# A change to a kernel

A Trainium2 kernel in raw Bass. Each change is traced through the code before it is run; then its result is given, and at the end why.

## The inputs

From the reference program:

~~~python
kernel_name = 'mk_gnn_preln_d4_gnn_r16_90c6fb'
~~~

The reference program's inputs, by name, type and shape:

~~~text
x: float32 [3125, 64]
src: int32 [100000]
dst: int32 [100000]
edge_attr_32: float32 [100000, 32]
edge_attr_64: float32 [100000, 64]
L0_gnn_Wq: float32 [3, 64, 64]
L0_gnn_bq: float32 [3, 64]
L0_gnn_Wk: float32 [3, 64, 64]
L0_gnn_bk: float32 [3, 64]
L0_gnn_Wv: float32 [3, 64, 64]
L0_gnn_bv: float32 [3, 64]
L0_gnn_We: float32 [3, 64, 64]
L0_gnn_Ws: float32 [3, 64, 64]
L0_gnn_bs: float32 [3, 64]
L0_gnn_ln_gamma: float32 [2, 64]
L0_gnn_ln_beta: float32 [2, 64]
L2_gnn_weight: float32 [96, 64]
L2_gnn_bias: float32 [64]
L3_gnn_W: float32 [64, 64]
L3_gnn_attn_l: float32 [64]
L3_gnn_attn_r: float32 [64]
L3_gnn_bias: float32 [64]
~~~

## The kernel

This version passes the check below. Parts that the changes do not touch are left out, as marked.

~~~python
import concourse.bass as bass
from concourse import mybir
from contextlib import ExitStack, contextmanager
N, E, D, D32, L = 3125, 100000, 64, 32, 3
P = 128
NB = (N + P - 1) // P
NP = NB * P
BT = 2
NG = -(-E // (BT * P))
T = NG + NB - 1
WIN_BATCHES = [45] * 8 + [30, 15, 10]
NC = 784
# ... lines 13 to 25 left out
NBAT = sum(WIN_BATCHES)
# ... lines 27 to 30 left out
WMAX = max(WIN_N)
QN = -(-P // BT) * BT
R_SLOTS = 110
RBAT = R_SLOTS // BT
RW = 162
# ... lines 36 to 45 stand in the diff
assert sum(ADJ_N) == T4 and NBAT == T and NB % 5 == 0 and WIN_T0[8] == 8 * WMAX
f32, i32, u16, bf16 = mybir.dt.float32, mybir.dt.int32, mybir.dt.uint16, mybir.dt.bfloat16
ALU = mybir.AluOpType
ACT = mybir.ActivationFunctionType
AX = mybir.AxisListType
ET = mybir.EngineType
class Steps:
    def __init__(self, eng, sem):
        self.eng, self.sem, self.base, self.n = eng, sem, 0, 0
# ... lines 55 to 66 left out
def phase(nc, names):
    with ExitStack() as c:
        sems = {n: c.enter_context(nc.semaphore(n)) for n in names.split()}
        with nc.Block() as block:
            yield block, sems
        nums = sorted(s.num for s in sems.values())
        at = [k for k in range(len(nums)) if not k or nums[k] != nums[k - 1] + 1] + [len(nums)]
        for k in range(len(at) - 1):
            nc.gpsimd.sem_clear(range(nums[at[k]], nums[at[k + 1] - 1] + 1))
        nc.all_engine_barrier()
def word_value(nc, eng, row, at):
    return word_values(nc, eng, row, at, 1)[0]
def word_values(nc, eng, row, at, n):
    return nc.values_load_multi_w_load_instructions(
        row[0:1, at:at + n], engines=[eng], min_val=0, max_val=(1 << 24) - 1,
        skip_runtime_bounds_check_because="the words hold fields of 24 bits together")[1]
def field(nc, word, at, bits, top):
    v = (word >> at) & ((1 << bits) - 1) if at else word & ((1 << bits) - 1)
    return nc.s_assert_within(v, 0, top, skip_runtime_bounds_check_because="the fields hold groups, blocks and windows of slots, in range for any edges")
def share(n, k, of):
    return range(n * k // of, n * (k + 1) // of)
def adjacency_slots(l, j):
    light, last = 196, NBAT - 4
    weigh = lambda k: 36 * min(k, light) + 100 * max(0, k - light) if l < 2 else k
    return share_weighed(ADJ_N[l], weigh(min(j, last)), weigh(min(j + 1, last)), weigh(last))
# ... lines 92 to 100 stand in the diff
        return o
def build(nc, a, out):
    x_d, src_d, dst_d, at_d = a["x"], a["src"], a["dst"], a["attr"]
    xt_t = nc.dram_tensor("node_table", (NP, D), f32).ap()
    xl_t = nc.dram_tensor("last_node_table", (NP, D + 2), f32).ap()
# ... lines 106 to 110 left out
    with ctx:
        sb = lambda n, s, d: ctx.enter_context(nc.sbuf_tensor(n, s, d))
        LOW, HIGH = NB * NP // 2, 8400
        arena = sb("arena", [P, LOW + HIGH], f32)
        adj3 = arena[:, 0:LOW].bitcast(bf16).rearrange("p (s n) -> p s n", n=NP)
# ... lines 116 to 118 left out
        identf = sb("identf", [P, P], f32)
# ... lines 120 to 123 left out
        ps = ctx.enter_context(nc.psum_tensor("ps", [P, 8 * 512], f32))
# ... lines 125 to 127 left out
        def V(off, *shape, dt=f32, parts=P):
            n = 1
            for s in shape:
                n *= s
            words = n if dt in (f32, i32) else (n + 1) // 2
            v = arena[0:parts, off:off + words]
            if dt != f32:
                v = v.bitcast(dt)
            if n % 2 and dt not in (f32, i32):
                v = v[:, 0:n]
            if len(shape) == 2:
                v = v.rearrange("p (a b) -> p a b", b=shape[1])
            if len(shape) == 3:
                v = v.rearrange("p (a b c) -> p a b c", b=shape[1], c=shape[2])
            return v
        def A(off, *shape, dt=f32, parts=P):
            return V(LOW + off, *shape, dt=dt, parts=parts)
        R = A(1625, NB, D)
        mem = Words(0, LOW + 1625)
        high = Words(LOW + 3225, LOW + HIGH)
        KEY4 = V(high.take(T4 * G4), T4, G4)
        LO4 = V(high.take(T4 * G4 // 2), T4, G4, dt=u16)
        iota1 = V(high.take(IW // 2), IW, dt=u16)
        w4 = high.take(T4)
# ... lines 152 to 167 left out
        WU = [V(mem.take(UW), UW) for _ in range(L)]
# ... lines 169 to 171 left out
        SLO = V(mem.take(NC // 2), NC, dt=u16)
        SHI = V(mem.take(NC // 2), NC, dt=u16)
        DEG = V(mem.take(NB), NB)
        H = V(mem.take(NB * (D + 2)), NB, D + 2)
        ONES = V(mem.take(P), P)
# ... lines 177 to 182 stand in the diff
                    out=RING[:, t % R_SLOTS, XO:XO + n], out_offset=None, in_=table[:, :],
                    in_offset=bass.IndirectOffsetOnAxis(ap=IDX[:, t:t + 1], axis=0)).then_inc(got[i % RBAT], 16)
        bc = lambda v, n=D: v.unsqueeze(2).to_broadcast([v.shape[0], v.shape[1], n])
        def cols(w):
            o = WIN_T0[w]
# ... lines 188 to 192 left out
        def norm_dve(dve, st, s, X, Y, call=1, tmp=A(5200, NB, D), stat=A(3225 + 1920, 2, NB)):
# ... lines 194 to 197 left out
            st.link(dve.tensor_tensor(tmp, Y, Y, ALU.mult))
            st.link(dve.tensor_reduce(ST2, tmp, AX.X, ALU.add))
            dve.tensor_scalar(ST2, ST2, 1.0 / D, EPS, ALU.mult, ALU.add).then_inc(s["var"], 1)
            dve.wait_ge(s["std"], call)
            st.link(dve.reciprocal(ST1, ST2))
            st.link(dve.tensor_tensor(Y, Y, bc(ST1), ALU.mult))
# ... lines 204 to 211 stand in the diff
            FS4 = V(tmp.take(NG4), NG4)
            CIO = V(tmp.take(max(NG, NG4)), max(NG, NG4))
            JK = V(tmp.take(NG), NG)
            QROW = V(tmp.take(QN), QN, parts=1)
            QP = V(tmp.take(1), 1)
            SLI = V(tmp.take(NC), NC, dt=i32)
            TC, TC4 = V(tmp.take(NWIN), NWIN), V(tmp.take(NQ), NQ)
            CNT, CNT4 = V(tmp.take(NWIN), NWIN), V(tmp.take(NQ), NQ)
            GI, GI4 = V(tmp.take(NWIN), NWIN, dt=i32), V(tmp.take(NQ), NQ, dt=i32)
            LO, LOW4 = V(tmp.take(NWIN), NWIN), V(tmp.take(NQ), NQ)
            TB = V(tmp.take(NWIN), NWIN)
            DG = V(tmp.take(NWIN * P), NWIN, P, dt=i32)
            DF = V(tmp.take(NWIN * P), NWIN, P)
            DZ = V(tmp.take(NWIN * P), NWIN, P)
            DB = V(tmp.take(NWIN * P // 2), NWIN, P, dt=bf16)
            D4 = V(tmp.take(NQ * G4 * P), NQ, G4 * P, dt=i32)
            S4 = V(tmp.take(NQ * G4 * P), NQ, G4 * P, dt=i32)
            H4 = V(tmp.take(NQ * G4 * P), NQ, G4 * P, dt=i32)
            r4, k4 = tmp.take(max(NQ * G4 * P, NB * D)), tmp.take(max(NQ * G4 * P, NB * D))
            R4, K4 = V(r4, NQ, G4 * P), V(k4, NQ, G4 * P)
            X0, XT = V(r4, NB, D), V(k4, NB, D)
            FR, LR = V(tmp.take(ROWS), ROWS, parts=1), V(tmp.take(ROWS), ROWS, parts=1)
            WH = V(tmp.take(ROWS), ROWS, parts=1)
            TR = V(tmp.take(IW), IW, parts=1)
            CI, BI, QI, RI, FI, FQ = [V(tmp.take(n), n, dt=i32, parts=1) for n in (T, T, T, 2 * NREG, T4, NG)]
            SRT = V(tmp.take(NC), NC, dt=i32)
            PK = V(tmp.take(NWW * ADJ_WIN), NWW * ADJ_WIN, parts=1)
# ... lines 239 to 244 stand in the diff
                sp.dma_start(F4, a["first_dst4"].rearrange("(o n) -> o n", o=1).to_broadcast([P, NG4])).then_inc(s["ldd"], 16)
                sp.dma_start(X0, blk(x_d)).then_inc(s["ldx"], 16)
                sp.dma_start(IDX, a["src_t"]).then_inc(s["lds"], 16)
                sp.dma_start(MQ[0:D], a["w_edge_key"]).then_inc(s["ldw"], 16)
                sp.dma_start(WQT[0:D], a["w_query_t"]).then_inc(s["ldw"], 16)
                for l in range(L):
                    sp.dma_start(WU[l][0:D + 1, AB:UW], a["w_skip"][l]).then_inc(s["ldw"], 16)
                sp.dma_start(WVE, a["w_edge_value"]).then_inc(s["ldw"], 16)
                sp.dma_start(BV, a["L0_gnn_bv"].rearrange("(o l) n -> o l n", o=1).to_broadcast([P, L, D])).then_inc(s["ldw"], 16)
                for q, n in ((0, "ln_gamma"), (1, "ln_beta")):
                    sp.dma_start(GB[:, :, q, :], a["L0_gnn_" + n].rearrange("(o l) n -> o l n", o=1).to_broadcast([P, L - 1, D]))\
                        .then_inc(s["ldw"], 16)
                sp.wait_ge(s["h"], 1)
                sp.dma_start(blk(xt_t), H[:, :, 0:D]).then_inc(s["xs"], 16)
                sp.wait_ge(s["c1"], 1)
                for to, fr in ((ring_row[:, 0:2 * NREG], RI[:, 0:2 * NREG]), (brow[:, 0:NREG], BI[:, 0:NREG]), (flag_row[:, 0:NFL], FI[:, 0:NFL]),
                               (free_row[:, 0:NG], FQ)):
                    sp.dma_start(to, fr).then_inc(s["wr"], 16)
                sp.wait_ge(s["row"], 1)
                sp.dma_start(row_t[0:WIN_T0[8], :].rearrange("(w p) e -> p w e", w=8), DB[0:WMAX, 0:8]).then_inc(s["wr"], 16)
                for w in range(8, NWIN):
                    sp.dma_start(row_t[WIN_T0[w]:WIN_T0[w] + WIN_N[w], :], DB[0:WIN_N[w], w]).then_inc(s["wr"], 16)
                sp.wait_ge(s["ldw"], 16 * 9)
                sp.wait_ge(s["wr"], 16 * 8)
            @block.gpsimd
            def _(pool):
# ... lines 271 to 273 left out
                iota(CIO, [[1, max(NG, NG4)]], 0, 0).then_inc(s["cio"], 1)
                iota(TC[:, 0:8], [[WMAX, 8]], 0, 1).then_inc(s["cio"], 1)
                for w in range(8, NWIN):
                    iota(TC[:, w:w + 1], [[1, 1]], WIN_T0[w], 1).then_inc(s["cio"], 1)
                iota(TC4, [[Q4, NQ]], 0, 1).then_inc(s["cio"], 1)
                iota(QROW, [[0, QN // BT], [1, BT]], 0, 0).then_inc(s["cio"], 1)
                pool.memset(ONES, 1.0).then_inc(s["cio"], 1)
                pool.memset(DG, 0).then_inc(s["ms"], 1)
                pool.memset(D4, 0).then_inc(s["ms"], 1)
                pool.memset(S4, 0).then_inc(s["ms"], 1)
                pool.memset(identf[:, :], 0.0).then_inc(s["ms"], 1)
                pool.memset(identz[:, :], 0.0).then_inc(s["ms"], 1)
                pool.wait_ge(s["ms"], 5)
                for m in (identf[:, :], identb):
                    pool.affine_select(out=m, in_=m, compare_op=ALU.not_equal, fill=1.0, base=0,
                                       pattern=[[-1, P]], channel_multiplier=1).then_inc(s["cst"], 1)
                iota(iota1, [[1, IW]], 1, 0).then_inc(s["cst"], 1)
                iota(iota0, [[1, P]], 0, 0).then_inc(s["cst"], 1)
                iota(pid1, [[1, 1]], 1, 1).then_inc(s["cst"], 1)
                pool.wait_ge(s["gi"], 1)
# ... lines 294 to 297 left out
                pool.wait_ge(s["gi"], 2)
# ... lines 299 to 303 left out
                pool.wait_ge(s["lds"], 16)
                pool.wait_ge(s["xs"], 16)
                for i in range(EARLY):
                    gather(pool, i, xt_t, D)
            @block.scalar
            def _(act):
                act.wait_ge(s["mm"], 1)
                act.wait_ge(s["cst"], 5)
                for l in range(L):
# ... lines 313 to 318 stand in the diff
                pe.matmul(ps[:, 1024:1025], QROW[:, 0:P], ONES[0:1, 0:1], start=True, stop=True).then_inc(s["qp"], 1)
                pe.wait_ge(s["ldw"], 16 * 9)
                for l in range(L):
                    ins = pe.matmul(ps[0:D + 1, 3584 + l * AB:3584 + (l + 1) * AB], WQT[0:D, l], MQ[0:D, l], start=True, stop=True)
                ins.then_inc(s["mm"], 1)
                pe.wait_ge(s["cst"], 5)
                pe.wait_ge(s["cnt"], 2)
                for w in range(NWIN):
                    n = WIN_N[w]
                    pe.matmul(ps[0:1, cols(w):cols(w) + n], CNT[0:n, w:w + 1], identf[0:n, 0:n], start=True, stop=True)
                pe.wait_ge(s["mc"], 1)
                for w in range(NQ):
# ... lines 331 to 336 stand in the diff
                        n, o = WIN_N[w], 1536 + 1024 * q + cols(w)
                        ins = pe.matmul(ps[0:1, o:o + n], DF[0:n, w, e:e + 1], identf[0:n, 0:n], start=True, stop=True)
                ins.then_inc(s["p2"], 1)
                pe.wait_ge(s["c1"], 1)
                pe.wait_ge(s["c3"], 1)
                for w in range(NWIN):
# ... lines 343 to 348 stand in the diff
                        o = keys_at(q, w)
                        for j in range(G4):
                            ins = pe.transpose(ps[:, o + j * Q4:o + (j + 1) * Q4], fr[0:Q4, w, j * P:(j + 1) * P], identf[0:Q4, 0:Q4])
                        ins.then_inc(s["ktr"], 1)
            @block.vector
            def _(dve):
                st = Steps(dve, s["st"])
# ... lines 356 to 369 left out
                dve.wait_ge(s["ldd"], 32)
                dve.wait_ge(s["cio"], 8)
# ... lines 372 to 378 left out
                dve.sem_inc(s["cnt"], 1)
                dve.wait_ge(s["qp"], 1)
# ... lines 381 to 384 left out
                ins.then_inc(s["gi"], 1)
# ... lines 386 to 390 left out
                dve.sem_inc(s["cnt"], 1)
                dve.tensor_copy(GI4[0:Q4], CNT4[0:Q4]).then_inc(s["gi"], 1)
                dve.wait_ge(s["ldx"], 16)
                dve.memset(H[:, :, D:D + 2], 1.0)
                norm_dve(dve, st, s, X0, H[:, :, 0:D], tmp=XT, stat=STAT)
                st.link(dve.tensor_scalar(H[:, :, 0:D], H[:, :, 0:D], 0.0, None, ALU.max))
                dve.sem_inc(s["h"], 1)
                dve.wait_ge(s["lds"], 16)
# ... lines 399 to 417 left out
                dve.wait_ge(s["p1"], 1)
                dve.wait_ge(s["mc"], 1)
# ... lines 420 to 444 left out
                dve.sem_inc(s["c1"], 1)
                dve.wait_ge(rec, 16 * NWIN)
                st.link(dve.tensor_copy(DF, DG))
                dve.sem_inc(s["c2"], 1)
# ... lines 449 to 455 left out
                dve.sem_inc(s["c3"], 1)
                st.link(dve.tensor_copy(DB, DZ))
                dve.sem_inc(s["row"], 1)
# ... lines 459 to 464 left out
                st.link(ins)
                sbke = V(SBKE, NWIN * (3 * P + 2), dt=bf16)
                st.link(dve.tensor_scalar(sbke, sbke, -BIG, None, ALU.mult))
                dve.wait_ge(s["p2"], 1)
                for k, o, n in ((0, 0, WIN_T0[5]), (512, WIN_T0[5], ROWS - WIN_T0[5])):
                    dve.tensor_copy(FR[:, o:o + n], ps[0:1, 1536 + k:1536 + k + n])
                    ins = dve.tensor_copy(LR[:, o:o + n], ps[0:1, 2560 + k:2560 + k + n])
                st.link(ins)
                st.link(dve.tensor_tensor(WH, FR, LR, ALU.not_equal))
                st.link(dve.memset(LKS, 1.0))
                st.link(dve.tensor_tensor(LKS[:, 1:ROWS], FR[:, 1:], LR[:, 0:ROWS - 1], ALU.not_equal))
                st.link(dve.tensor_tensor(CFD, WH, LKS[:, 0:ROWS], ALU.add))
                st.link(dve.tensor_tensor(CBD[:, 0:ROWS], WH, LKS[:, 1:ROWS + 1], ALU.add))
                for v in (CFD, CBD[:, 0:ROWS], LKS):
                    ins = dve.tensor_scalar(v, v, -BIG, None, ALU.mult)
                st.link(ins)
                dve.wait_ge(s["p3"], 1)
# ... lines 482 to 496 left out
                dve.sem_inc(s["key"], 1)
                for q, to in enumerate((LO4, KEY4)):
                    for w in range(NQ):
                        dve.wait_ge(s["ktr"], (NQ * q + w) // 2 * 2 + 2)
# ... lines 501 to 503 left out
        def conv(l):
            last, hist = l == L - 1, l < 2
            CW = AB + D32 if last else AB
            table, XG = (xl_t, D + 2) if last else (xt_t, D)
# ... lines 508 to 526 stand in the diff
            EX = V(m.take(P), P)
            CFX = [V(m.take(WMAX + 1), WMAX + 1, parts=1) for _ in range(2)]
            CBX = V(m.take(WMAX + 1), WMAX + 1, parts=1)
            FG = [V(m.take(WMAX), WMAX, parts=1) for _ in range(2)]
            DL = V(m.take(2), 2, parts=1)
            FC = V(m.take(2), 2)
            RS = V(m.take(1), 1)
            OHL = [V(m.take(P), 2, P, dt=bf16) for _ in range(2)]
            OHH = [V(m.take(NB + 1), 2, NB + 1, dt=bf16) for _ in range(2)]
            RD, IND = V(m.take(NB), NB), V(m.take(NB), NB)
            SS = [V(m.take(10), 2, 5) for _ in range(2)]
            BI = V(m.take(5 * D), 5, D)
            UPS = [ps[:, 512 * k:512 * k + BT * AB] for k in range(2)]
            BPS = [ps[:, 1024 + 512 * k:1024 + 512 * k + CW] for k in range(2)]
            small = Words(3072, 3584)
# ... lines 542 to 562 left out
            names = " ".join(f"eld{k}" for k in range(LOADS))
            names += " free landed rwl0 rwl1 st ast pst ht hc up uc sq oht pu pr woh bmm add oh hm turned scanned ends chained spread rescale shifted expd pturned weights"
            names += " ah am acp kst nd skb at atc no yd hn xst deg root var std"
            with phase(nc, names) as (block, s):
                eld = [s[f"eld{k}"] for k in range(LOADS)]
                rwl = [s[f"rwl{k}"] for k in range(2)]
                @block.gpsimd
                def _(pool):
                    st = Steps(pool, s["pst"])
                    for i in range(EARLY if l == 0 else 0, NG):
                        if i >= RBAT:
# ... lines 574 to 580 stand in the diff
                        st.link(pool.tensor_tensor(SK[:, b], SK[:, b], BI, ALU.add))
                        pool.sem_inc(s["skb"], 1)
                @block.sync
                def _(sp):
                    def report(i):
                        sp.wait_ge(got[i % RBAT], 16 * BT * (l * len(range(i % RBAT, NG, RBAT)) + i // RBAT + 1))
                        sp.wait_ge(eld[i % LOADS], 16 * (i // LOADS + 1))
                        sp.sem_inc(s["landed"], 1)
                    for i in range(NG):
                        if i >= RBAT:
                            sp.wait_ge(s["bmm"], word_value(nc, ET.SP, free_row, i - RBAT + 1) & 1023)
                            sp.sem_inc(s["free"], 1)
                        r = (BT * i) % R_SLOTS
                        sp.dma_start(RING[:, r:r + BT, 0:XO], at_v[i]).then_inc(eld[i % LOADS], 16)
                        if i >= LAG:
                            report(i - LAG)
                    for i in range(NG - LAG, NG):
                        report(i)
                    if not last:
                        to, n = (xl_t, D + 2) if l == 1 else (xt_t, D)
                        for i in range(5):
                            sp.wait_ge(s["hn"], i + 1)
                            sp.dma_start(blk(to)[:, 5 * i:5 * i + 5], H[:, 5 * i:5 * i + 5, 0:n]).then_inc(s["xst"], 16)
                        sp.wait_ge(s["xst"], 80)
                @block.scalar
                def _(act):
                    st = Steps(act, s["ast"])
# ... lines 608 to 618 stand in the diff
                    def one_hot_rows(j):
                        r = j // 5
                        act.wait_ge(rwl[r % 2], 16 * (r // 2 + 1))
                        if j >= 6:
                            act.wait_ge(s["pu"], j - 5)
                        o = OHT[j % 6]
                        act.activation(o, ROWB[r % 2][:, (j % 5) * BT * P:(j % 5 + 1) * BT * P], ACT.Square, bias=pid1, scale=-1.0)\
# ... lines 626 to 630 left out
                    def copy_counts(k):
# ... lines 632 to 634 left out
                        act.activation(ACC[(adj0 + k) % 3], WPS, ACT.Copy).then_inc(s["acp"], 1)
# ... lines 636 to 646 left out
                    for w in range(NWIN):
# ... lines 648 to 662 left out
                        act.activation(PT[w % 2][:, 0:n], TPS[:, 0:n], ACT.Copy).then_inc(s["weights"], 1)
                    act.wait_ge(s["kst"], 16 * adjn)
                    if l == 1:
                        act.wait_ge(s["deg"], 1)
                        act.activation(DIS[:, :], DIS[:, :], ACT.Sqrt).then_inc(s["root"], 1)
                    for i in range(5):
                        act.wait_ge(s["at"], i + 1)
# ... lines 670 to 696 stand in the diff
                            pe.wait_ge(s["pr"], j - 1)
                        for q in range(BT):
                            ins = pe.matmul(UPS[j % 2][:, q * AB:(q + 1) * AB], OHT[j % 6][:, q * P:(q + 1) * P],
                                            U[:, bass.ds(b, 1), :].rearrange("p a b -> p (a b)"), start=True, stop=True)
                        ins.then_inc(s["pu"], 1)
                    def aggregate(j):
                        if j % REGS == 0:
                            rings[0] = word_value(nc, ET.PE, ring_row, j // REGS * 2)
                        pe.wait_ge(s["woh"], j + 1)
# ... lines 706 to 708 left out
                        for q in range(BT):
                            ins = pe.matmul(BPS[j % 2][:, 0:AB], WOH[j % 2][:, q],
                                            RINGS[:, bass.ds(r, 1), q, D32:D32 + AB].rearrange("p o f -> p (o f)"),
                                            start=q == 0, stop=q == BT - 1)
                        if last:
                            for q in range(BT):
                                ins = pe.matmul(BPS[j % 2][:, AB:CW], WOD[j % 2][:, q],
# ... lines 716 to 742 left out
                    for w in range(NWIN + 1):
# ... lines 744 to 758 left out
                        pe.transpose(LPS[0:n, :], AL[w % 2][:, 0:n], identf[:, :]).then_inc(s["turned"], 1)
                        pe.wait_ge(s["scanned"], w + 1)
                        pe.matmul(RPS[:, 0, 0:n], FW[0:n, P - 1:P], identf[0:n, 0:n], start=True, stop=True)
                        pe.matmul(RPS[:, 1, 0:n], MX[0:n, 0:1], identf[0:n, 0:n], start=True, stop=True).then_inc(s["ends"], 1)
# ... lines 763 to 765 left out
                        for q in range(2):
                            ins = pe.matmul(CPS[0:n, q:q + 1], FG[q][:, 0:n], identf[0:1, 0:1], start=True, stop=True)
                        ins.then_inc(s["spread"], 1)
                        pe.wait_ge(s["expd"], w + 1)
                        pe.transpose(TPS[:, 0:n], EX[0:n, :], identf[0:n, 0:n]).then_inc(s["pturned"], 1)
                    def turn(i):
                        if i >= 2:
                            pe.wait_ge(s["atc"], i - 1)
                        for c in range(5):
                            o = 1024 * (i % 2) + c * P
                            ins = pe.transpose(ps[:, o:o + P], AGG[:, 5 * i + c, 0:P], identf[:, :])
                        ins.then_inc(s["at"], 1)
# ... lines 778 to 780 left out
                    for i in range(5):
                        if i < 4:
                            turn(i + 1)
                        pe.wait_ge(s["atc"], i + 1)
                        if i >= 2:
                            pe.wait_ge(s["yd"], i - 1)
                        for c in range(5):
# ... lines 788 to 793 stand in the diff
                    dve.memset(AGG, 0.0)
                    if l == 0:
# ... lines 796 to 810 stand in the diff
                            regs[1], regs[2] = word_values(nc, ET.DVE, ring_row, j // REGS * 2, 2)
                        k, done = j % REGS, regs[2] & 511
                        dve.wait_ge(s["landed"], done + ((regs[2] >> (7 + 2 * k)) & 3) if k else done)
                        dve.wait_ge(s["pu"], j + 1)
                        if j >= 3:
                            dve.wait_ge(s["pr"], j - 2)
                        w = window_of(j)
                        for q in range(BT):
                            c = BT * j + q - WIN_T0[w]
                            row = RINGS[:, bass.ds(field(nc, regs[1], 6 * (j % REGS), 6, RBAT - 1), 1), q, D32:D32 + AB].rearrange("p o f -> p (o f)")
                            ins = dve.scalar_tensor_tensor(PR[j % 3][:, q], UPS[j % 2][:, q * AB:(q + 1) * AB], 1.0, row, ALU.mult, ALU.mult, accum_out=AL[w % 2][:, c:c + 1])
# ... lines 822 to 836 left out
                    def weighted(j, q):
                        w, t = window_of(j), BT * j + q
                        if last and q == 0 and j % REGS == 0:
# ... lines 840 to 847 left out
                        if last:
                            scale = RINGS[:, bass.ds(field(nc, regs[3], 6 * (j % REGS), 6, RBAT - 1), 1), q, RW - 1:RW].rearrange("p o f -> p (o f)")
                            ins = dve.tensor_scalar(WOD[j % 2][:, q], iota1[:, 0:P], DZT[:, t:t + 1], scale, ALU.is_equal, ALU.mult)
                        if q == BT - 1:
                            ins.then_inc(s["woh"], 1)
# ... lines 853 to 857 left out
                    def softmax(w, b):
# ... lines 859 to 868 left out
                        dve.wait_ge(s["ends"], w + 1)
# ... lines 870 to 885 left out
                        if w:
                            dve.wait_ge(s["rescale"], w)
                            dve.wait_ge(s["add"], sum(WIN_BATCHES[:w]) + w - 1)
                            to = AGG[:, bass.ds(b, 1), 0:AB].rearrange("p a b -> p (a b)")
# ... lines 890 to 921 left out
                    if l == 1:
                        dve.tensor_scalar(DIS[:, :], DEG, 1.0, None, ALU.add).then_inc(s["deg"], 1)
                        dve.wait_ge(s["root"], 1)
                        st.link(dve.reciprocal(DIS[:, :], DIS[:, :]))
                        st.link(dve.tensor_copy(H[:, :, D + 1], DIS[:, :]))
                    if last:
                        dve.tensor_copy(e32[:, :, :], AGG[:, :, AB:CW])
                    def centre(i):
                        b, y, v = slice(5 * i, 5 * i + 5), Y[i % 2], SS[i % 2]
                        dve.wait_ge(s["no"], i + 1)
                        if i >= 2:
                            dve.wait_ge(s["hn"], i - 1)
                        o = 2048 + 512 * (i % 2)
                        st.link(dve.tensor_tensor(y, ps[:, o:o + 5 * D].rearrange("p (a b) -> p a b", b=D), bc(RD[:, b]), ALU.mult))
                        dve.sem_inc(s["yd"], 1)
                        dve.wait_ge(s["skb"], i + 1)
                        st.link(dve.tensor_tensor(y, y, SK[:, b], ALU.add))
                        if last:
                            dve.tensor_scalar(R[:, b], y, 0.0, None, ALU.max).then_inc(s["hn"], 1)
# ... lines 941 to 946 left out
                        dve.tensor_scalar(v[:, 1], v[:, 1], 1.0 / D, EPS, ALU.mult, ALU.add).then_inc(s["var"], 1)
                    def scale(i):
                        b, y, v = slice(5 * i, 5 * i + 5), Y[i % 2], SS[i % 2]
                        dve.wait_ge(s["std"], i + 1)
# ... lines 951 to 953 left out
                        dve.tensor_tensor(H[:, b, 0:D], y, GB[:, l:l + 1, 1, :].to_broadcast([P, 5, D]), ALU.add).then_inc(s["hn"], 1)
                    centre(0)
                    for i in range(1, 5):
                        centre(i)
                        if not last:
                            scale(i - 1)
                    if not last:
# ... lines 961 to 965 left out
        def residual_store(sp, s):
            sp.wait_ge(s["xr"], 1)
            sp.dma_start(blk(res_t), X).then_inc(s["wr"], 16)
            sp.wait_ge(s["wr"], 16)
        TMPL, STATL = A(6410, NB, D), A(8010, 2, NB)
# ... lines 971 to 981 left out
        with phase(nc, "cl0 cl1 cl2 cl3 cl4 cr0 cr1 cr2 cr3 cr4 one ld st ex exd ln lnd xr wr var std") as (block, s):
            landed, laid = [s[f"cl{k}"] for k in range(NST)], [s[f"cr{k}"] for k in range(NST)]
            @block.sync
            def _(sp):
# ... lines 986 to 991 left out
            @block.scalar
            def _(act):
                def lay(k):
                    to, from_ = chunk(k)
                    act.wait_ge(landed[k % NST], 16 * (k // NST + 1))
                    act.activation(to, from_, ACT.Copy).then_inc(laid[k % NST], 1)
# ... lines 998 to 1009 left out
            @block.gpsimd
            def _(pool):
# ... lines 1012 to 1016 left out
            @block.tensor
            def _(pe):
                pe.wait_ge(s["one"], 1)
# ... lines 1020 to 1026 left out
            @block.vector
            def _(dve):
# ... lines 1029 to 1033 left out
                st = Steps(dve, s["st"])
                dve.memset(ONEB, 1.0).then_inc(s["one"], 1)
# ... lines 1036 to 1045 left out
                dve.sem_inc(s["xr"], 1)
                lay(mine[2])
                mean, var = STATL[:, 0], STATL[:, 1]
# ... lines 1049 to 1052 left out
                st.link(dve.tensor_reduce(var, TMPL, AX.X, ALU.add))
                dve.tensor_scalar(var, var, 1.0 / D, EPS, ALU.mult, ALU.add).then_inc(s["var"], 1)
                lay(mine[4])
                dve.wait_ge(s["std"], 1)
                st.link(dve.reciprocal(mean, var))
# ... lines 1058 to 1067 left out
        SS = [stage[:, 1920 + 10 * k:1930 + 10 * k].rearrange("p (a b) -> p a b", b=5) for k in range(2)]
# ... lines 1069 to 1088 left out
        def spread_pe(pe, g3, d0, o, ready=None):
            for q in range(5):
                if ready:
                    ready(q)
                for c in range(5):
                    for sx in range(5 * q, 5 * q + 5):
                        last = pe.matmul(ps[:, o + 256 * c:o + 256 * c + 3 * D], adj3[:, sx, bass.ds((d0 + c) * P, P)],
                                         g3[:, sx].rearrange("p a b -> p (a b)"), start=sx == 0 and c % 2 == 0,
                                         stop=sx == NB - 1, skip_group_check=True)
            return last
# ... lines 1099 to 1101 left out
        names = "rt rtd g0 ps pm st xl ld alr w3t w3c wlr wx att tt tc po pr var std hn ht hc z er zc erc"
        with phase(nc, names) as (block, s):
            NS = STEPS * 5
            @block.sync
            def _(sp):
# ... lines 1107 to 1112 left out
            @block.scalar
            def _(act):
                act.wait_ge(s["rt"], 1)
                act.activation(VEC(1), VEC(0), ACT.Sqrt).then_inc(s["rtd"], 1)
                act.wait_ge(s["w3t"], 1)
                act.activation(SQ[0:D, 0], ps[0:D, 3584:3584 + D], ACT.Copy).then_inc(s["w3c"], 1)
                for i in range(5):
                    act.wait_ge(s["var"], i + 1)
                    act.activation(SS[i % 2][:, 1], SS[i % 2][:, 1], ACT.Sqrt).then_inc(s["std"], 1)
                act.wait_ge(s["ps"], NS)
                act.activation(SE[:, :, D:DE], e32[:, :, :], ACT.Copy).then_inc(s["att"], 1)
                def copy_sums(i):
# ... lines 1125 to 1127 left out
                    act.activation(SET[i % 2][0:DE, :], T2P, ACT.Copy).then_inc(s["tc"], 1)
                def root(i):
                    act.wait_ge(s["var"], 5 + i + 1)
                    act.activation(SS[i % 2][:, 1], SS[i % 2][:, 1], ACT.Sqrt).then_inc(s["std"], 1)
                def copy_nodes(i):
                    act.wait_ge(s["ht"], i + 1)
                    if i:
                        act.wait_ge(s["er"], i)
                    act.activation(HT3, T3P, ACT.Copy).then_inc(s["hc"], 1)
                def copy_right(i):
                    act.wait_ge(s["er"], i + 1)
                    act.activation(ERT[:, 640 * i:640 * (i + 1)], ERP, ACT.Copy).then_inc(s["erc"], 1)
                copy_sums(0)
                for i in range(6):
# ... lines 1142 to 1145 left out
                    if i < 5:
                        root(i)
                    if i:
                        copy_right(i - 1)
            @block.tensor
            def _(pe):
# ... lines 1152 to 1163 left out
                pe.transpose(ps[0:D, 3584:3584 + D], W3E[0:D, 0:D], identf[0:D, 0:D]).then_inc(s["w3t"], 1)
# ... lines 1165 to 1170 left out
                def turn_sums(i):
# ... lines 1172 to 1174 left out
                    for c in range(5):
                        ins = pe.transpose(T2P[:, c * P:(c + 1) * P], SE[:, 5 * i + c], identf[:, :])
# ... lines 1177 to 1184 left out
                def turn_nodes(i):
                    pe.wait_ge(s["hn"], i + 1)
                    if i:
                        pe.wait_ge(s["hc"], i)
                    for c in range(5):
                        ins = pe.transpose(T3P[:, c * P:(c + 1) * P], YH[i % 2][:, c], identf[:, :])
                    ins.then_inc(s["ht"], 1)
                def project_nodes(i):
                    pe.wait_ge(s["hc"], i + 1)
# ... lines 1194 to 1216 left out
            @block.vector
            def _(dve):
                st = Steps(dve, s["st"])
                dve.sem_inc(s["pm"], 2)
# ... lines 1221 to 1223 left out
                for q in range(5):
# ... lines 1225 to 1227 left out
                    dve.sem_inc(s["g0"], 1)
# ... lines 1229 to 1231 left out
                def power(i, k, d):
# ... lines 1233 to 1235 left out
                    dve.sem_inc(s["pm"], 1)
                    st.link(dve.tensor_tensor(G[:, b], G[:, b], bc(VEC(2)[:, b]), ALU.mult))
                    st.link(dve.tensor_tensor(G[:, b], G[:, b], C0[:, b], ALU.add))
                def step(i, k, d):
                    power(i, k, d)
                    st.link(split3(dve, st, G[:, 5 * d:5 * d + 5], G3[1 - k][:, 5 * d:5 * d + 5]))
                    dve.sem_inc(s["g0"], 1)
                def spread_of(x, y, v):
# ... lines 1244 to 1247 left out
                    dve.tensor_scalar(v[:, 1], v[:, 1], 1.0 / D, EPS, ALU.mult, ALU.add).then_inc(s["var"], 1)
# ... lines 1249 to 1264 left out
                for d in range(5):
                    power(STEPS // 2 - 1, 1, d)
                    b, v = slice(5 * d, 5 * d + 5), SS[d % 2]
# ... lines 1268 to 1270 left out
                    dve.wait_ge(s["std"], d + 1)
# ... lines 1272 to 1275 left out
                    dve.sem_inc(s["g0"], 1)
# ... lines 1277 to 1281 left out
                def add_sums(i):
                    b, y, v = slice(5 * i, 5 * i + 5), YH[i % 2], SS[i % 2]
                    dve.wait_ge(s["po"], i + 1)
                    if i >= 2:
                        dve.wait_ge(s["ht"], i - 1)
                    st.link(dve.tensor_tensor(y, P2P, bc(DIS[:, b]), ALU.mult))
                    dve.sem_inc(s["pr"], 1)
                    st.link(dve.tensor_tensor(XS[:, b], XS[:, b], y, ALU.add))
                    spread_of(XS[:, b], y, v)
                    dve.wait_ge(s["std"], 5 + i + 1)
# ... lines 1292 to 1294 left out
                    dve.scalar_tensor_tensor(y, y, 0.2, y, ALU.mult, ALU.max).then_inc(s["hn"], 1)
                def copy_projected(i):
                    dve.wait_ge(s["z"], i + 1)
                    dve.tensor_copy(Z[:, 5 * i:5 * i + 5, 0:D], ZP[:, :, 0:D])
                    dve.tensor_copy(EL[:, 5 * i:5 * i + 5], ZP[:, :, D]).then_inc(s["zc"], 1)
                for i in range(6):
                    if i < 5:
                        add_sums(i)
                    if i:
                        copy_projected(i - 1)
# ... lines 1305 to 1323 left out
        with phase(nc, "lim lims limb sel mn1 st mn t1 dg t2 xr ex mx mu mm oc bl b3 wr oh ot") as (block, s):
            @block.sync
            def _(sp):
                sp.dma_start(B3, a["L3_gnn_bias"].rearrange("(o n) -> o n", o=1).to_broadcast([P, D])).then_inc(s["bl"], 16)
                for i in range(NCH):
                    sp.wait_ge(s["oc"], i + 1)
                    full = min(5 * i + 5, FB)
                    sp.dma_start(out[5 * i * P:full * P, :].rearrange("(b p) f -> p b f", p=P), XS[:, 5 * i:full]).then_inc(s["wr"], 16)
                sp.dma_start(out[FB * P:N, :], XS[0:N - FB * P, FB]).then_inc(s["wr"], 16)
                sp.wait_ge(s["wr"], 16 * (NCH + 1))
            @block.gpsimd
            def _(pool):
                pool.wait_ge(s["bl"], 16)
                pool.tensor_tensor(XS, XS, B3.unsqueeze(1).to_broadcast([P, NB, D]), ALU.add).then_inc(s["b3"], 1)
            @block.scalar
            def _(act):
                act.wait_ge(s["sel"], 1)
                def copy_sums(i):
                    act.wait_ge(s["mm"], NB * (i + 1))
                    act.activation(TURNED[i % 2], EOT, ACT.Copy).then_inc(s["oh"], 1)
# ... lines 1344 to 1356 left out
            @block.tensor
            def _(pe):
                pe.wait_ge(s["lim"], 1)
                for q in range(2):
                    ins = pe.transpose(ps[0:1, 3072 + q * P:3072 + (q + 1) * P], LIM[:, q:q + 1], identf[:, :])
# ... lines 1362 to 1364 left out
                def turn_maxima(i):
                    pe.wait_ge(s["mn"], NB * (i + 1))
                    for c in range(5):
                        ins = pe.transpose(MEL[:, c * P:(c + 1) * P], MN[:, c * P:(c + 1) * P], identf[:, :])
# ... lines 1369 to 1373 left out
                def turn_sums(i):
# ... lines 1375 to 1377 left out
                    for c in range(5):
                        ins = pe.transpose(EOS[:, c * (D + 1):(c + 1) * (D + 1)], TURNED[i % 2][:, c * P:(c + 1) * P],
                                           identf[0:D + 1, 0:D + 1])
# ... lines 1381 to 1383 left out
                for i in range(NCH):
                    for sx in range(NB):
# ... lines 1386 to 1395 left out
                        ins.then_inc(s["mm"], 1)
# ... lines 1397 to 1400 left out
            def _(dve):
                st = Steps(dve, s["st"])
# ... lines 1403 to 1405 left out
                dve.sem_inc(s["lim"], 1)
# ... lines 1407 to 1410 left out
                dve.sem_inc(s["limb"], 1)
# ... lines 1412 to 1417 left out
                dve.sem_inc(s["sel"], 1)
# ... lines 1419 to 1435 left out
                def shifts(i):
# ... lines 1437 to 1444 left out
                    dve.sem_inc(s["xr"], 1)
# ... lines 1446 to 1448 left out
                def counted(t):
                    i, sx = t // NB, t % NB
                    dve.wait_ge(s["mx"], t + 1)
                    if t >= 2:
                        dve.wait_ge(s["mm"], t - 1)
# ... lines 1454 to 1520 left out
~~~

## The check

Each version is built for the chip and then run in the instruction-level simulator with its race detector on. The run must end, and the outputs must be finite and agree with the reference within bounds. A version can fail by a data race, a semaphore race, a deadlock, NaN or inf, wrong values, a read of memory that it has not written, or a refusal by the build. The simulator fills memory that was never written with NaN and refuses most reads of bytes that still belong to an earlier tile.

## Change 1, to the kernel above

~~~diff
--- before.py
+++ after.py
@@ -36,10 +36,11 @@
 XO = D32 + D
 AB = 2 * D + 1
 UW = AB + D
-EARLY, LOADS, LAG = 24, 8, 4
+EARLY, LOADS, LAG = 12, 8, 4
 REGS = 4
 NREG = -(-T // REGS)
 HIST = NC // 4
+PAIRS_FIRST = 5
 STEPS, TELE = 10, 0.1
 EPS = 1e-5
 BIG = 1e30
@@ -92,9 +93,11 @@
 def share_weighed(n, a, b, of):
     return range(n * a // of, n * b // of)
 class Words:
-    def __init__(self, at, end):
-        self.at, self.end = at, end
+    def __init__(self, at, end, hole=None):
+        self.at, self.end, self.hole = at, end, hole
     def take(self, n):
+        if self.hole and self.at <= self.hole[0] < self.at + n:
+            self.at = self.hole[1]
         o = self.at
         self.at += n
         assert self.at <= self.end, (self.at, self.end)
@@ -177,6 +180,10 @@
         layer_mem = mem.at
         RING = V(layer_mem, R_SLOTS, RW)
         RINGS = V(layer_mem, RBAT, BT, RW)
+        u_mem = layer_mem + R_SLOTS * RW
+        U = V(u_mem, NB, AB)
+        SK = V(u_mem + NB * AB, NB, D)
+        u_end = u_mem + NB * AB + NB * D
         def gather(pool, i, table, n):
             for t in range(BT * i, BT * i + BT):
                 pool.indirect_dma_start(
@@ -204,8 +211,8 @@
         def norm_act(act, s, call=1, stat=A(3225 + 1920, 2, NB)):
             act.wait_ge(s["var"], call)
             act.activation(stat[:, 1], stat[:, 1], ACT.Sqrt).then_inc(s["std"], 1)
-        tmp = Words(layer_mem + EARLY * BT * RW, LOW + 3225)
-        with phase(nc, "qp ldd ldx ldw lds cst cio cnt gi ms p1 p2 p3 c1 c2 c3 mm mc st var std h row tr key ktr kc xs wr") as (block, s):
+        tmp = Words(layer_mem + EARLY * BT * RW, LOW + 3225, (u_mem, u_end))
+        with phase(nc, "qp ldd ldx ldw lds cst cio cnt gi ms p1 p2 p3 c1 c2 c3 mm mc st var std h row tr key ktr kc xs wr ht hc up uc") as (block, s):
             FD = V(tmp.take(NG), NG, dt=i32)
             F4 = V(tmp.take(NG4), NG4, dt=i32)
             FS = V(tmp.take(NG), NG)
@@ -239,6 +246,11 @@
             MQ = V(tmp.take(L * AB), L, AB)
             WQT = V(tmp.take(L * (D + 1)), L, D + 1)
             STAT = V(tmp.take(2 * NB), 2, NB)
+            h_tmp = Words(high.at, LOW + HIGH)
+            PT0 = [V(h_tmp.take(2 * P), 2, P) for _ in range(2)]
+            PTP = [ps[0:D + 1, 3072 + 2 * P * k:3072 + 2 * P * (k + 1)].rearrange("p (a b) -> p a b", b=P) for k in range(2)]
+            PUP = ps[:, 3584:3584 + 2 * UW].rearrange("p (a b) -> p a b", b=UW)
+            PAIRS = [range(2 * r, min(2 * r + 2, NB)) for r in range((NB + 1) // 2)]
             @block.sync
             def _(sp):
                 sp.dma_start(FD, a["first_dst"].rearrange("(o n) -> o n", o=1).to_broadcast([P, NG])).then_inc(s["ldd"], 16)
@@ -313,6 +325,22 @@
                     act.activation(WU[l][0:D + 1, 0:AB], ps[0:D + 1, 3584 + l * AB:3584 + (l + 1) * AB], ACT.Copy, scale=D ** -0.5)
                 act.activation(TR, iota1[0:1, :], ACT.Copy).then_inc(s["mc"], 1)
                 norm_act(act, s, stat=STAT)
+                def copy_turned(r):
+                    act.wait_ge(s["ht"], r + 1)
+                    if r >= 2:
+                        act.wait_ge(s["up"], r - 1)
+                    n = len(PAIRS[r])
+                    act.activation(PT0[r % 2][0:D + 1, 0:n], PTP[r % 2][:, 0:n], ACT.Copy).then_inc(s["hc"], 1)
+                def copy_projected(r):
+                    act.wait_ge(s["up"], r + 1)
+                    b, n = PAIRS[r][0], len(PAIRS[r])
+                    act.activation(U[:, b:b + n], PUP[:, 0:n, 0:AB], ACT.Copy)
+                    act.activation(SK[:, b:b + n], PUP[:, 0:n, AB:UW], ACT.Copy).then_inc(s["uc"], 1)
+                copy_turned(0)
+                for r in range(len(PAIRS)):
+                    if r + 1 < len(PAIRS):
+                        copy_turned(r + 1)
+                    copy_projected(r)
             @block.tensor
             def _(pe):
                 pe.wait_ge(s["cio"], 8)
@@ -331,6 +359,24 @@
                     ins = pe.matmul(ps[0:1, cols4(w):cols4(w) + Q4], CNT4[0:Q4, w:w + 1], identf[0:Q4, 0:Q4],
                                     start=True, stop=True)
                 ins.then_inc(s["p1"], 1)
+                def turn_pair(r):
+                    if r >= 2:
+                        pe.wait_ge(s["hc"], r - 1)
+                    for k, b in enumerate(PAIRS[r]):
+                        ins = pe.transpose(PTP[r % 2][:, k], H[:, b, 0:D + 1], identf[:, :])
+                    ins.then_inc(s["ht"], 1)
+                def project_pair(r):
+                    pe.wait_ge(s["hc"], r + 1)
+                    if r:
+                        pe.wait_ge(s["uc"], r)
+                    for k in range(len(PAIRS[r])):
+                        ins = pe.matmul(PUP[:, k], PT0[r % 2][0:D + 1, k], WU[0][0:D + 1, :], start=True, stop=True)
+                    ins.then_inc(s["up"], 1)
+                pe.wait_ge(s["h"], 1)
+                turn_pair(0)
+                for r in range(PAIRS_FIRST):
+                    turn_pair(r + 1)
+                    project_pair(r)
                 pe.wait_ge(s["c2"], 1)
                 for q, e in ((0, 0), (1, P - 1)):
                     for w in range(NWIN):
@@ -343,6 +389,10 @@
                     n = WIN_N[w]
                     pe.transpose(ps[:, cols(w):cols(w) + n], DZ[0:n, w], identf[0:n, 0:n])
                 pe.matmul(ps[:, 1024:1024 + NWIN], ONES[0:1, :], DZ[0:1, :, 0], start=True, stop=True).then_inc(s["p3"], 1)
+                for r in range(PAIRS_FIRST, len(PAIRS)):
+                    if r + 1 < len(PAIRS):
+                        turn_pair(r + 1)
+                    project_pair(r)
                 pe.wait_ge(s["key"], 1)
                 for q, fr in enumerate((R4, K4)):
                     for w in range(NQ):
@@ -508,19 +558,25 @@
             m = Words(layer_mem, LOW + 1625)
             r_mem = Words(LOW + 1625, LOW + 3225)
             h_mem = Words(high.at, LOW + HIGH)
-            m.take(R_SLOTS * RW)
-            U = V(m.take(NB * AB), NB, AB)
-            SK = V(m.take(NB * D), NB, D)
+            m.at = u_end
             AGG = V(m.take(NB * CW), NB, CW)
             woh, oht = m.take(max(4 * BT * P, 10 * P)), m.take(max(3 * BT * P, 15 * D))
             WOH = [V(woh + q * BT * P, BT, P) for q in range(2)]
             WOD = [V(woh + q * BT * P, BT, P) for q in range(2, 4)]
-            HT = AT = [V(woh + 5 * P * q, 5 * P) for q in range(2)]
+            AT = [V(woh + 5 * P * q, 5 * P) for q in range(2)]
             OHT = [V(oht + q * BT * P, BT * P) for q in range(3)] + [e32[:, :, :].rearrange("p a b -> p (a b)")[:, BT * P * q:BT * P * (q + 1)] for q in range(3)]
             Y = [V(oht + 5 * D * q, 5, D) for q in range(2)]
             SQ = V(oht + 10 * D, 5, D)
             PR = [V(r_mem.take(BT * AB), BT, AB) for _ in range(3)]
-            ROWB = [V(h_mem.take(5 * BT * P // 2), 5 * BT * P, dt=bf16) for _ in range(2)]
+            rowb = h_mem.take(5 * BT * P)
+            ROWB = [V(rowb + q * 5 * BT * P // 2, 5 * BT * P, dt=bf16) for q in range(2)]
+            HT = [V(rowb + q * 5 * P, 5, P) for q in range(2)]
+            HTP = [ps[0:D + 1, o:o + P] for o in (1664, 1792, 1920, 2368, 2880)]
+            HTP3 = ps[0:D + 1, 1664:2048].rearrange("p (a b) -> p a b", b=P)
+            HTP2 = ps[0:D + 1, 2368:3392].rearrange("p (a b) -> p a b", b=512)[:, :, 0:P]
+            PUA = ps[:, 3072:4096].rearrange("p (a b) -> p a b", b=512)[:, :, 0:2 * UW].rearrange("p a (c d) -> p a c d", c=2)
+            PUB = ps[:, 640:640 + UW]
+            PU = [PUA[:, c // 2, c % 2] for c in range(4)] + [PUB]
             AL = [V(m.take(WMAX), WMAX) for _ in range(2)]
             PT = [V(m.take(WMAX), WMAX) for _ in range(2)]
             LG, FW, MX = [V(r_mem.take(P), P) for _ in range(3)]
@@ -574,7 +630,6 @@
                             pool.wait_ge(s["free"], i - RBAT + 1)
                         gather(pool, i, table, XG)
                     pool.wait_ge(s["nd"], 1)
-                    pool.wait_ge(s["uc"], 5)
                     for i in range(5):
                         b = slice(5 * i, 5 * i + 5)
                         st.link(pool.tensor_tensor(BI, bc(IND[:, b]), BV[:, l:l + 1, :].to_broadcast([P, 5, D]), ALU.mult))
@@ -608,11 +663,6 @@
                     for r in range(2):
                         act.dma_start(ROWB[r], row_t[5 * BT * r:5 * BT * (r + 1), :].rearrange("(o t) e -> o (t e)", o=1)
                                       .to_broadcast([P, 5 * BT * P])).then_inc(rwl[r], 16)
-                    for i in range(5):
-                        act.wait_ge(s["ht"], i + 1)
-                        if i >= 2:
-                            act.wait_ge(s["up"], i - 1)
-                        act.activation(HT[i % 2][0:D + 1, :], ps[0:D + 1, 3072:3712], ACT.Copy).then_inc(s["hc"], 1)
                     def load_rows(r):
                         act.dma_start(ROWB[r % 2], row_t[5 * BT * r:5 * BT * (r + 1), :].rearrange("(o t) e -> o (t e)", o=1)
                                       .to_broadcast([P, 5 * BT * P])).then_inc(rwl[r % 2], 16)
@@ -670,27 +720,33 @@
                         if i >= 2:
                             act.wait_ge(s["no"], i - 1)
                         act.activation(AT[i % 2], ps[:, 1024 * (i % 2):1024 * (i % 2) + 5 * P], ACT.Copy).then_inc(s["atc"], 1)
+                    def root(i):
+                        act.wait_ge(s["var"], i + 1)
+                        act.activation(SS[i % 2][:, 1], SS[i % 2][:, 1], ACT.Sqrt).then_inc(s["std"], 1)
+                    def copy_turned(i):
+                        act.wait_ge(s["ht"], i + 1)
+                        if i >= 2:
+                            act.wait_ge(s["up"], i - 1)
+                        act.activation(HT[i % 2][0:D + 1, 0:3], HTP3, ACT.Copy)
+                        act.activation(HT[i % 2][0:D + 1, 3:5], HTP2, ACT.Copy).then_inc(s["hc"], 1)
+                    def copy_projected(i):
+                        act.wait_ge(s["up"], i + 1)
+                        b = 5 * i
+                        act.activation(U[:, b:b + 4].rearrange("p (a c) d -> p a c d", c=2), PUA[:, :, :, 0:AB], ACT.Copy)
+                        act.activation(U[:, b + 4], PUB[:, 0:AB], ACT.Copy)
+                        act.activation(SK[:, b:b + 4].rearrange("p (a c) d -> p a c d", c=2), PUA[:, :, :, AB:UW], ACT.Copy)
+                        act.activation(SK[:, b + 4], PUB[:, AB:UW], ACT.Copy).then_inc(s["uc"], 1)
                     if not last:
+                        root(0)
                         for i in range(5):
-                            act.wait_ge(s["var"], i + 1)
-                            act.activation(SS[i % 2][:, 1], SS[i % 2][:, 1], ACT.Sqrt).then_inc(s["std"], 1)
+                            if i < 4:
+                                root(i + 1)
+                            copy_turned(i)
+                            if i:
+                                copy_projected(i - 1)
+                        copy_projected(4)
                 @block.tensor
                 def _(pe):
-                    for i in range(5):
-                        if i:
-                            pe.wait_ge(s["hc"], i)
-                        for c in range(5):
-                            ins = pe.transpose(ps[0:D + 1, 3072 + c * P:3072 + (c + 1) * P], H[:, 5 * i + c, 0:D + 1], identf[:, :])
-                        ins.then_inc(s["ht"], 1)
-                        pe.wait_ge(s["hc"], i + 1)
-                        if i >= 2:
-                            pe.wait_ge(s["uc"], i - 1)
-                        for c in range(5):
-                            o = 1536 * (i % 2) + 512 * (c // 2) + UW * (c % 2)
-                            ins = pe.matmul(ps[:, o:o + UW], HT[i % 2][0:D + 1, c * P:(c + 1) * P], WU[l][0:D + 1, :],
-                                            start=True, stop=True)
-                        ins.then_inc(s["up"], 1)
-                    pe.wait_ge(s["uc"], 5)
                     def expand(j, b):
                         pe.wait_ge(s["oht"], j + 1)
                         if j >= 2:
@@ -788,6 +844,19 @@
                             o = 2048 + 512 * (i % 2) + c * D
                             ins = pe.matmul(ps[:, o:o + D], AT[i % 2][:, c * P:(c + 1) * P], WVE[:, l], start=True, stop=True)
                         ins.then_inc(s["no"], 1)
+                    for i in range(0 if last else 5):
+                        pe.wait_ge(s["hn"], i + 1)
+                        if i:
+                            pe.wait_ge(s["hc"], i)
+                        for c in range(5):
+                            ins = pe.transpose(HTP[c], H[:, 5 * i + c, 0:D + 1], identf[:, :])
+                        ins.then_inc(s["ht"], 1)
+                        pe.wait_ge(s["hc"], i + 1)
+                        if i:
+                            pe.wait_ge(s["uc"], i)
+                        for c in range(5):
+                            ins = pe.matmul(PU[c], HT[i % 2][0:D + 1, c], WU[l + 1][0:D + 1, :], start=True, stop=True)
+                        ins.then_inc(s["up"], 1)
                 @block.vector
                 def _(dve):
                     st = Steps(dve, s["st"])
@@ -796,15 +865,6 @@
                         dve.memset(RING[:, :, XO + D:XO + D + 1], 1.0)
                     dve.memset(CFX[0], -BIG)
                     st.link(dve.memset(CBX, -BIG))
-                    for i in range(5):
-                        dve.wait_ge(s["up"], i + 1)
-                        o, b = 1536 * (i % 2), 5 * i
-                        four = ps[:, o:o + 1024].rearrange("p (a b) -> p a b", b=512)[:, :, 0:2 * UW].rearrange("p a (c d) -> p a c d", c=2)
-                        one = ps[:, o + 1024:o + 1024 + UW]
-                        dve.tensor_copy(U[:, b:b + 4].rearrange("p (a c) d -> p a c d", c=2), four[:, :, :, 0:AB])
-                        dve.tensor_copy(U[:, b + 4], one[:, 0:AB])
-                        dve.tensor_copy(SK[:, b:b + 4].rearrange("p (a c) d -> p a c d", c=2), four[:, :, :, AB:UW])
-                        dve.tensor_copy(SK[:, b + 4], one[:, AB:UW]).then_inc(s["uc"], 1)
                     regs = {}
                     def product(j):
                         if j % REGS == 0:
~~~

### Trace

1. The hunks in order.
 - `EARLY` drops from 24 to 12, and `PAIRS_FIRST = 5` is new.
 - `Words` gains a `hole` that `take` jumps over.
 - `U` and `SK` move to a fixed place after `RING`, ending at `u_end`.
 - `tmp` starts at `layer_mem + EARLY*BT*RW` with that hole; the first phase gains the semaphores `ht hc up uc`.
 - `h_tmp`, `PT0`, `PTP` (columns 3072..3584), `PUP` (3584..3970) and `PAIRS` are new.
 - ACT in the first phase gains `copy_turned` and `copy_projected`.
 - PE in the first phase gains `turn_pair` and `project_pair`: the turns of pairs 0..5 and the projections of pairs 0..4 between `p1` and the `c2` wait, the rest between `p3` and the `key` wait.
 - In `conv`, the layout changes, `HT` shares bytes with `ROWB`, and `HTP*`, `PUA`, `PUB` are new.
 - In `conv`, the projection at the start is removed from ACT, PE and DVE, and Pool's `uc` wait goes. A projection for layer l+1 is added at the end.

2. Constants. NB = 25, AB = 129, UW = 193. RING is 110*162 = 17820 words, U is 3225 and SK is 1600, so the hole is 4825 words. The early gathers fill 12*2 = 24 slots, 3888 words, which is exactly where `tmp` starts. `conv(0)` continues from `EARLY`, so no batch is skipped. The gathers stay clear of `tmp`.

3. Space in `tmp`. The start moves back by 3888 words and the hole takes 4825, a net loss of 937 words plus whatever gap precedes the hole. The totals of `mem` and some constants (NQ, G4, NG4) are left out, so the sum cannot be formed. `take` itself is right: with `at == hole[0]` it jumps, and an item that would cross the start of the hole also jumps.

4. Operands of the new projection. WU[0] columns AB:UW come from DMA, and PE has waited `ldw` 16*9 (1+1+3+1+1+2 = 9). Columns 0:AB come from ACT, earlier in ACT's FIFO than the activation that increments `hc`. H comes from DVE, with column D set to 1.0 before `h`, and PE waits `h`. A pair's PUP is 386 columns in bank 7, within one bank. ACT's reads of bank 7 for WU precede its first `hc`, and `project_pair(0)` waits `hc >= 1`. These are covered.

5. Could the new waits make a cycle? PE waits `h` after `p1`. DVE reaches `h` through `std` from ACT, which needs `mm`, `cst` and `var`, none of them behind `h`. For pair r, ACT waits `ht` r+1 and, from r = 2, `up` r-1. PE issues turn(0), turn(1), project(0), turn(2), and so on. turn(5) waits `hc >= 4` and project(4) waits `uc >= 4`. ACT can go on to copy_turned(5), copy_projected(4), and then stops on `up >= 6` until PE is past `p3`. The `p3` and `key` signals do not depend on the later pairs. No cycle.

6. Within the pairs: which bank holds the two PTP halves? PTP[0] is 3072..3328 and PTP[1] is 3328..3584, both in bank 6 (3072..3584). After turn_pair(0) increments `ht`, ACT may read PTP[0], while turn_pair(1) has no wait and writes PTP[1]. turn_pair(2) waits only `hc >= 1`, while copy_turned(1) may be reading PTP[1]. So PE writes and ACT reads the same bank and quadrants with nothing between them. The Trainium skill's PSUM page says that such accesses collide even on disjoint columns. This suspicion stays open as a real fault.

7. Does anything else use bank 6 in this phase? The `p2` matmuls write `o = 1536 + 1024 * q + cols(w)`. DVE reads them back as `ps[0:1, 2560 + k:2560 + k + n]`, with k = 512 for the second part. That part starts at column 3072 and has n = ROWS - WIN_T0[5]. Windows hold 2 tiles per batch: WIN_T0[5] = 450 and 830 tiles in all, so n = 380 and the last-key row occupies partition 0 of columns 3072..3452. It lies on PTP[0] entirely and on the start of PTP[1].

8. Order before `p2`. The first loop ends with r = 4: turn_pair(5) into PTP[1], then project_pair(4). project_pair(4) waits `hc >= 5`, not 6. PE then waits `c2` and writes `p2`, including partition 0 of 3328..3452. ACT's copy_turned(5) reads PTP[1] partitions 0..64 after `ht >= 6`. The printed `c2` comes from DVE after `rec`, and DVE's printed waits contain no `hc`. If the matmul lands first, feature 0 of pair 5 is overwritten. Nothing printed orders the two.

9. Order after `p2`. PE waits `c1` and `c3`, issues `p3`, then r = 5 runs turn_pair(6). Its only wait is `hc >= 5`, met long before. It writes `PTP[0]`, ps[0:65, 3072:3328]. DVE's order is `c2`, then `c3`, then `row`, some vector work, `dve.wait_ge(s["p2"], 1)`, and only then `LR[:, o:o + n]` from ps[0:1, 3072:3452]. So `c3` is raised before DVE reads that row, and gives PE no evidence that the read is done. DVE also has the `SBKE` scaling before its `p2` wait, so PE can get there first. Columns 3072..3328 of partition 0 are then written by PE and read by DVE with no order: a direct overlap of bytes.

10. Can another wait close step 9? project_pair(5) waits `hc >= 6` and `uc >= 5`, both from ACT. ACT's printed waits in this part are `ht` and `up`, raised by PE itself. None is raised by DVE after the LR copy. The next DVE signal to PE is `key`, waited only after all the pairs. The suspicion holds.

11. The end of `conv`. HTP[0..2] are 1664..2048 in bank 3, past the turn buffer that ends at 1664. PUB is 640..833, past 0..640. PUA lies in banks 6 and 7 and PU[c] stays in one bank. HT on ROWB comes after ACT's own reads of ROWB. `up`, `uc` and `hc` count 1..5 consistently, and WU[l+1] exists since l is 0 or 1. HTP[3] at 2368 shares bank 4 with the `no` result at 2048..2368: after `hn >= 1` PE transposes into bank 4, while DVE's centre(2), issued after scale(0), reads bank 4. This is another bank conflict without an order.

12. The waits removed from `conv`. Pool's `uc` wait protected SK. SK is now written in an earlier phase, and the phase ends in `all_engine_barrier`. The first layer's U and SK are complete when ACT ends its stream. This closes.

13. Weighing. No cycle or illegal operand was found; the unformed `tmp` total leaves some room for a build refusal. The overlap of turn_pair(6) with DVE's LR read has no order on any schedule, and steps 6, 8 and 11 add further unordered accesses of one bank. The race detector should report PSUM accesses of PE against ACT or DVE in bank 6 in the first phase. Forecast: a data race.

Verdict before the run: it fails with a data race (chance of passing: 4 in 100).

### Result

The version failed with a data race.

~~~text
PsumBankConflict: PSUM bank conflict (core 0): Activation READ(ps) and the earlier PE WRITE(ps) both use PSUM bank 6, partitions 0-31, and nothing orders them: the earlier instruction is PE instruction #24 and engine Activation is only synchronized with PE instructions through #22.
Prior Instruction I-360 :  PE Matmult out=[dt.float32@ps_set+3456:[[4096, 65], [1, 128]]] in=[dt.float32@identf_set:[[128, 128], [1, 128]], dt.float32@arena_set+8405:[[48400, 128], [1, 65]]] start_tensor_calc=True stop_tensor_calc=True is_transpose=True tile_size=(128, 128) tile_position=(0, 0)  update:S[ht]++1
Current Instruction I-254 : ACT Activation wait:S[ht]>=1 out=[dt.float32@arena_set+45925:[[48400, 65], [1, 256]]] in=[dt.float32@ps_set+3072:[[4096, 65], [1, 256]], 0, 1, 0] func=ActivationFunctionType.Copy  update:S[hc]++1
~~~

## Trying a fix

Step 6 found this: I-360 is the second transpose of `turn_pair(1)`, column 3456; I-254 is `copy_turned(0)` reading `PTP[0]`, both bank 6. This repair takes separate banks and an order against steps 8 and 9's rows; for step 11's `HTP2` it takes a bank that no DVE read uses any more by then.

~~~diff
--- before.py
+++ after.py
@@ -41,5 +41,4 @@
 NREG = -(-T // REGS)
 HIST = NC // 4
-PAIRS_FIRST = 5
 STEPS, TELE = 10, 0.1
 EPS = 1e-5
@@ -249,5 +248,5 @@
             h_tmp = Words(high.at, LOW + HIGH)
             PT0 = [V(h_tmp.take(2 * P), 2, P) for _ in range(2)]
-            PTP = [ps[0:D + 1, 3072 + 2 * P * k:3072 + 2 * P * (k + 1)].rearrange("p (a b) -> p a b", b=P) for k in range(2)]
+            PTP = [ps[0:D + 1, 2560 + 512 * k:2560 + 512 * k + 2 * P].rearrange("p (a b) -> p a b", b=P) for k in range(2)]
             PUP = ps[:, 3584:3584 + 2 * UW].rearrange("p (a b) -> p a b", b=UW)
             PAIRS = [range(2 * r, min(2 * r + 2, NB)) for r in range((NB + 1) // 2)]
@@ -374,8 +373,11 @@
                     ins.then_inc(s["up"], 1)
                 pe.wait_ge(s["h"], 1)
+                pe.wait_ge(s["c1"], 1)
                 turn_pair(0)
-                for r in range(PAIRS_FIRST):
-                    turn_pair(r + 1)
+                for r in range(len(PAIRS)):
+                    if r + 1 < len(PAIRS):
+                        turn_pair(r + 1)
                     project_pair(r)
+                pe.wait_ge(s["uc"], len(PAIRS))
                 pe.wait_ge(s["c2"], 1)
                 for q, e in ((0, 0), (1, P - 1)):
@@ -390,8 +392,4 @@
                     pe.transpose(ps[:, cols(w):cols(w) + n], DZ[0:n, w], identf[0:n, 0:n])
                 pe.matmul(ps[:, 1024:1024 + NWIN], ONES[0:1, :], DZ[0:1, :, 0], start=True, stop=True).then_inc(s["p3"], 1)
-                for r in range(PAIRS_FIRST, len(PAIRS)):
-                    if r + 1 < len(PAIRS):
-                        turn_pair(r + 1)
-                    project_pair(r)
                 pe.wait_ge(s["key"], 1)
                 for q, fr in enumerate((R4, K4)):
@@ -572,7 +570,7 @@
             ROWB = [V(rowb + q * 5 * BT * P // 2, 5 * BT * P, dt=bf16) for q in range(2)]
             HT = [V(rowb + q * 5 * P, 5, P) for q in range(2)]
-            HTP = [ps[0:D + 1, o:o + P] for o in (1664, 1792, 1920, 2368, 2880)]
+            HTP = [ps[0:D + 1, o:o + P] for o in (1664, 1792, 1920, 0, P)]
             HTP3 = ps[0:D + 1, 1664:2048].rearrange("p (a b) -> p a b", b=P)
-            HTP2 = ps[0:D + 1, 2368:3392].rearrange("p (a b) -> p a b", b=512)[:, :, 0:P]
+            HTP2 = ps[0:D + 1, 0:2 * P].rearrange("p (a b) -> p a b", b=P)
             PUA = ps[:, 3072:4096].rearrange("p (a b) -> p a b", b=512)[:, :, 0:2 * UW].rearrange("p a (c d) -> p a c d", c=2)
             PUB = ps[:, 640:640 + UW]
~~~

The two halves of `PTP` get banks 5 and 6. All pairs run after `c1`, when DVE has likely read the `p1` rows, and `uc` at 13 ends ACT's reads before `p2`. `HTP2` moves to bank 0, free after `atc` 5. `c1` depends on no pair, so no cycle is seen. The risks are a left-out DVE read of bank 7 after `c1` and a hidden fault elsewhere in `conv`. Chance of passing: 77 in 100.

The patched version passed the check.

The pass confirms that splitting `PTP` over banks 5 and 6 ends the reported conflict, and the check saw no second one; it was not run on a chip. That DVE has read the `p1` rows by `c1` was a guess at left-out lines. No run tested the `HTP2` hunk alone. Waiting for `uc` at 13 before `p2` orders step 8's accesses. Step 9's are ordered because every pair now stands before `p2` in PE's program, and DVE reads that row only after its wait for `p2`. The price is that no pair can run beside DVE's work before `c1` or after `p3`, as the change had allowed.

## Why change 1 failed

The deciding rule, in the message and on the Trainium skill's PSUM page, is that two engines must be ordered per bank and quadrant, not per address. Before the change the projection in `conv` had one turn buffer, and PE waited for `hc` before each later turn, so PE never wrote it during ACT's copy.

A chip would be harmed where the accesses overlap in time: the PSUM page measures PSUM_COLLISION and wrong read data, disjoint columns included.

The trace in hindsight. Step 6 decided it: it named exactly the reported pair.

Step 5, "then stops on `up >= 6`", is false: ACT's next call is `copy_turned(6)`, which first waits `ht >= 7`. Its conclusion of no cycle stands.

Step 11, "DVE's centre(2), issued after scale(0), reads bank 4", is false as an unordered read: the fifth round of `no` matmuls waits `yd >= 3`, so that read is over. The remaining overlaps are `centre(4)` in bank 4 and, through 2880, `centre(3)` in bank 5.

Steps 8, 9 and 11 name pairs that the message does not settle. The patched version has none of these: PE issues all pairs before `p2`, the wait for `uc` ends ACT's reads of them, and the two outlying transposes move to bank 0. Most of the body of `cols` is left out, but DVE's printed reads of the `p2` results give the extent that step 7 uses.

To carry over. When a change double-buffers a PSUM tile between two engines, compute the bank and the quadrants of each half. Halves that share a bank and a quadrant need ordering as if they were one buffer, and a later access to that bank and quadrant by another engine must be ordered after the reader.
